# A change to a kernel

A Trainium2 kernel in Tile for eight cores. Each change is traced through the code before it is run; then its result is given, and at the end why.

## The inputs

From the reference program:

~~~python
kernel_name = 'mk_vit_tower_cls_d1_tok_img768_r4_6aee12'
~~~

The reference program's inputs, by name, type and shape, before any split over the cores:

~~~text
x: bfloat16 [64, 3, 224, 224]
cls_tok: bfloat16 [1, 1, 192]
L0_tok_ln1_g: bfloat16 [768]
L0_tok_ln1_b: bfloat16 [768]
L0_tok_W_proj: bfloat16 [768, 192]
L0_tok_b_proj: bfloat16 [192]
L0_tok_ln2_g: bfloat16 [192]
L0_tok_ln2_b: bfloat16 [192]
L0_tok_pos_embedding: bfloat16 [1, 197, 192]
L0_tok_cls_token: bfloat16 [1, 1, 192]
L0_attn_qkv_w: bfloat16 [2304, 192]
L0_attn_proj_w: bfloat16 [192, 768]
L0_attn_proj_b: bfloat16 [192]
L0_attn_tab_kv: bfloat16 [30, 64]
L0_attn_tab_kh: bfloat16 [30, 64]
L0_attn_tab_vv: bfloat16 [30, 64]
L0_attn_tab_vh: bfloat16 [30, 64]
L0_ffn_w_fc_sh: bfloat16 [192, 192]
L0_ffn_w_proj_sh: bfloat16 [192, 192]
L0_ffn_w1: bfloat16 [8, 192, 192]
L0_ffn_w2: bfloat16 [8, 192, 192]
L0_ffn_router_w: bfloat16 [8, 192]
L0_ffn_balance_bias: bfloat16 [8]
~~~

## The kernel

This version passes the check below.

~~~python
import numpy as np
import ml_dtypes
import concourse.bass as bass
import concourse.tile as tile
from concourse import mybir
BF = mybir.dt.bfloat16
FH = mybir.dt.float16
F32 = mybir.dt.float32
I32 = mybir.dt.int32
U32 = mybir.dt.uint32
ALU = mybir.AluOpType
ACT = mybir.ActivationFunctionType
AX = mybir.AxisListType
EPS = 1e-5
NI = 8
N = 198
T = NI * N
D = 192
H = 12
QT = 99
SCALE = 0.125
def input_shard_spec():
    return {"x": (("core_a", "core_b", "hbm"), None, None, None)}
def _consts():
    ident = np.eye(128, dtype=np.float32)
    t = np.arange(N)
    r = t - 1
    oh = np.zeros((29, N), np.float32)
    for a in range(15):
        oh[a] = (r // 14 == a) & (t >= 1)
    for a in range(14):
        oh[15 + a] = (r % 14 == a) & (t >= 1)
    ohv = np.concatenate([oh, np.ones((1, N), np.float32)], 0)
    return ident, oh, ohv.T.copy()
def kernel(tc, ins, outs):
    nc = tc.nc
    out = outs[0]
    bf = ml_dtypes.bfloat16
    ident_np, oh_np, ohv_np = _consts()
    ident_d = nc.inline_tensor(ident_np.astype(bf), name="c_ident")
    oh_d = nc.inline_tensor(np.concatenate([np.tile(oh_np, (1, 24)), np.zeros((35, 24 * N), np.float32)]).astype(bf), name="c_oh")
    zero_d = nc.inline_tensor(np.zeros((35, 9504), bf), name="c_zero")
    ohv_d = nc.inline_tensor(np.ascontiguousarray(np.broadcast_to(
        ohv_np.reshape(2, QT, 1, 30).transpose(1, 0, 2, 3), (QT, 2, H, 30))).reshape(QT, -1).astype(bf), name="c_ohv")
    iota_d = nc.inline_tensor(np.arange(8, dtype=np.float32).reshape(1, 8), name="c_iota")
    A = lambda name: ins[name][:]
    x = ins["x"][:]
    with tc.sbuf_pool(name="persist", bufs=1) as pp, \
            tc.tile_pool(name="dram", bufs=1, space=bass.MemoryType.DRAM) as dp, \
            tc.psum_pool(name="ps", bufs=1) as psp:
        def bank(shape, dt=F32):
            return psp.tile(shape, dt, tag="m", bufs=4, name="m")
        def bank2():
            return psp.tile([128, 2, 512], F32, tag="s", bufs=2, name="s")
        ident = pp.tile([128, 128], BF, name="ident")
        identh = pp.tile([128, 128], FH, name="identh")
        xT = pp.tile([128, 2, T], FH, name="xT")
        bigA = pp.tile([128, 10752], BF, name="bigA")
        bigB = pp.tile([112, 11520], BF, name="bigB")
        bigC = pp.tile([128, 6336], BF, name="bigC")
        OT = bigA[:, 0:6 * T].rearrange("p (t n) -> p t n", t=6)
        OTb = bigC[0:90].rearrange("p (t n) -> p t n", t=4)
        UT = pp.tile([128, 2, 2, 2, 180], BF, name="UT")
        Zt = bigB[0:90].rearrange("p (a g s d) -> p a g s d", a=2, g=2, s=15)
        pT = pp.tile([128, 6, D], BF, name="pT")
        w1s = pp.tile([96, 2, 8 * D], BF, name="w1s")
        wsh = pp.tile([96, 2, 256], BF, name="wsh")
        w2s = pp.tile([128, 12, D], BF, name="w2s")
        w2sh = pp.tile([128, 2, D], BF, name="w2sh")
        rwT = pp.tile([96, 2, 8], BF, name="rwT")
        idc = pp.tile([97, 2, 96], BF, name="idc")
        bb8 = pp.tile([QT, 8], BF, name="bb8")
        iota = pp.tile([QT, 8], F32, name="iota")
        ones = pp.tile([128, 128], BF, name="ones")
        nc.vector.memset(ones[:], 1.0)
        rl_all = pp.tile([QT, 16, 12], F32, name="rl_all")
        epst = pp.tile([128, 1], F32, name="epst")
        nc.vector.memset(epst[:], EPS)
        nc.scalar.preload_act_table_set("natural_log_exp_and_others")
        def rstd(dst, mv):
            np_ = dst.shape[0]
            nc.scalar.activation(dst, mv, ACT.Ln, bias=epst[0:np_])
            nc.scalar.activation(dst, dst, ACT.Exp, scale=-0.5)
        Bd = [dp.tile([15, H, T], BF, name=f"Bd{i}") for i in range(2)]
        Zd = [dp.tile([H, 30, D], BF, name=f"Zd{i}") for i in range(2)]
        h0D = dp.tile([NI, N, D], F32, name="h0D")
        cD = dp.tile([4, 8, 396], BF, name="cD")
        pb_pool = tc.sbuf_pool(name="pb", bufs=1)
        pbp = pb_pool.__enter__()
        wT = pbp.tile([128, 2, 2304], BF, name="wT")
        QQ = pbp.tile([128, 2 * H * 396], BF, name="QQ")
        Qs = [QQ[:, i * H * 396:(i + 1) * H * 396].rearrange("p (h n) -> p h n", h=H) for i in range(2)]
        Ks = [pbp.tile([128, H, 396], BF, name=f"K{i}") for i in range(2)]
        VV = pbp.tile([128, 3 * 2 * H * 94], BF, name="VV")
        Pt = [pbp.tile([128, 2, 396], BF, name=f"P{i}") for i in range(4)]
        Vs = [VV[:, i * 2 * H * 94:(i + 1) * 2 * H * 94].rearrange("p (t h d) -> p t h d", t=2, h=H) for i in range(3)]
        with tc.sbuf_pool(name="pa", bufs=1) as pa:
            img = bigA[0:112].rearrange("p (c f) -> p c f", c=3)
            W = bigC[:, 3456:4608].rearrange("p (a c d) -> p a c d", a=2, c=3)
            g1 = pa.tile([128, 2, 3], BF, name="g1")
            b1 = pa.tile([128, 2, 3], BF, name="b1")
            bp = pa.tile([1, D], BF, name="bp")
            def load_img(c):
                nc.sync.dma_start(out=img[:, c], in_=x[:, c].rearrange("b (h p) w -> b h (p w)", h=14))
            load_img(0)
            nc.scalar.dma_start(out=ident[:], in_=ident_d[:])
            nc.sync.dma_start(out=W, in_=A("L0_tok_W_proj").rearrange("(a f c) d -> f a c d", a=2, c=3))
            nc.scalar.dma_start(out=g1[:], in_=A("L0_tok_ln1_g").rearrange("(a f c) -> f a c", a=2, c=3))
            nc.scalar.dma_start(out=b1[:], in_=A("L0_tok_ln1_b").rearrange("(a f c) -> f a c", a=2, c=3))
            nc.gpsimd.dma_start(out=bp[:], in_=A("L0_tok_b_proj").unsqueeze(0))
            load_img(1)
            load_img(2)
            b2 = pa.tile([112, D], BF, name="b2")
            nc.gpsimd.dma_start(out=b2[:], in_=A("L0_tok_ln2_b").partition_broadcast(112))
            g2 = pa.tile([112, D], BF, name="g2")
            nc.gpsimd.dma_start(out=g2[:], in_=A("L0_tok_ln2_g").partition_broadcast(112))
            pos = A("L0_tok_pos_embedding")
            cls = pa.tile([2, D], BF, name="cls")
            nc.gpsimd.dma_start(out=cls[0:1], in_=A("cls_tok")[0])
            nc.gpsimd.dma_start(out=cls[1:2], in_=A("L0_tok_cls_token")[0])
            cadd = pa.tile([2, D], BF, name="cadd")
            nc.vector.memset(cadd[:], 0.0)
            nc.gpsimd.dma_start(out=cadd[1:2], in_=pos[0, 0:1, :])
            tabs = pa.tile([60, 2, 64], BF, name="tabs")
            tabv = pa.tile([60, 2, 64], BF, name="tabv")
            for dst, kv, kh in ((tabs, "L0_attn_tab_kv", "L0_attn_tab_kh"), (tabv, "L0_attn_tab_vv", "L0_attn_tab_vh")):
                nc.gpsimd.dma_start(out=dst[0:30, 0], in_=A(kv))
                nc.gpsimd.dma_start(out=dst[30:60, 0], in_=A(kh))
            t0 = pa.tile([96, 2, 64], BF, name="t0")
            nc.gpsimd.dma_start(out=t0[:, 0], in_=A("L0_attn_tab_vv")[0].partition_broadcast(96))
            nc.gpsimd.dma_start(out=t0[:, 1], in_=A("L0_attn_tab_vh")[0].partition_broadcast(96))
            pb = pa.tile([96, 2], BF, name="pb")
            nc.gpsimd.dma_start(out=pb[:], in_=A("L0_attn_proj_b").rearrange("(k p) -> p k", p=96))
            rwn = pa.tile([8, D], BF, name="rwn")
            nc.gpsimd.dma_start(out=rwn[:], in_=A("L0_ffn_router_w")[:, :])
            nc.gpsimd.dma_start(out=bb8[:], in_=A("L0_ffn_balance_bias").partition_broadcast(QT))
            nc.gpsimd.dma_start(out=iota[:], in_=iota_d[0].partition_broadcast(QT))
            posb = pa.tile([112, 14, D], BF, name="posb")
            nc.sync.dma_start(
                out=posb[:], in_=pos[0, 1:197, :].rearrange("(h w) d -> h (w d)", h=14).unsqueeze(0).to_broadcast([NI, 14, 14 * D]))
            qkvn = bigC[:, 0:3456].rearrange("p (t c) -> p t c", t=18)
            qv = A("L0_attn_qkv_w").rearrange("(t p) c -> p t c", p=128)
            for q in range(3):
                nc.sync.dma_start(out=qkvn[:, q * 6:q * 6 + 6], in_=qv[:, q * 6:q * 6 + 6])
            pwn = bigC[0:96, 4608:6144].rearrange("p (k e) -> p k e", k=2)
            nc.sync.dma_start(out=pwn, in_=A("L0_attn_proj_w").rearrange("(k p) e -> p k e", p=96))
            ohv = pa.tile([QT, 2, H, 30], BF, name="ohv")
            nc.sync.dma_start(out=ohv[:].rearrange("p t h a -> p (t h a)"), in_=ohv_d[:, :])
            nc.sync.dma_start(out=xT[96:128].bitcast(BF).rearrange("p k n -> p (k n)"), in_=zero_d[0:32, 0:2 * T])
            nc.sync.dma_start(out=wT[96:128].rearrange("p k n -> p (k n)"), in_=zero_d[0:32, 0:4608])
            for i in range(2):
                nc.sync.dma_start(out=Ks[i][64:128].rearrange("p h n -> p (h n)"), in_=oh_d[:, :])
            nc.vector.memset(wsh[:], 0.0)
            nc.vector.memset(w2sh[64:128, 1], 0.0)
            nc.vector.memset(UT[96:128], 0.0)
            for k in range(2):
                nc.sync.dma_start(out=w1s[:, k].rearrange("p (e h) -> p e h", e=8),
                                  in_=A("L0_ffn_w1").rearrange("e (k p) h -> k p e h", p=96)[k])
            nc.sync.dma_start(out=wsh[:, :, 0:D], in_=A("L0_ffn_w_fc_sh").rearrange("(k p) h -> p k h", p=96))
            nc.sync.dma_start(out=w2s[:], in_=A("L0_ffn_w2").rearrange("e h c -> (e h) c").rearrange("(m p) c -> p m c", p=128))
            nc.sync.dma_start(out=w2sh[:, 0], in_=A("L0_ffn_w_proj_sh")[0:128, :])
            nc.sync.dma_start(out=w2sh[0:64, 1], in_=A("L0_ffn_w_proj_sh")[128:192, :])
            jj = [(a, c) for c in range(3) for a in range(2)]
            Wg = pa.tile([128, 6, D], F32, name="Wg")
            Wgb = pa.tile([128, 6, D], FH, name="Wgb")
            Wc = pa.tile([128, 6, D + 1], FH, name="Wc")
            onesh = pa.tile([128, 128], FH, name="onesh")
            nc.vector.tensor_copy(onesh[:], ones[:])
            nc.gpsimd.memset(Wc[:, :, D:D + 1], 1.0)
            imv = img.rearrange("p c (y w q) -> p c w y q", y=16, q=16)
            imr = bigB[:, 0:10752].rearrange("p (w c f) -> p w c f", w=14, c=3)
            nc.vector.tensor_copy(imr[:, :, 0].rearrange("p w (y q) -> p w y q", q=16), imv[:, 0])
            nc.vector.tensor_copy(identh[:], ident[:])
            nc.vector.tensor_copy(imr[:, :, 1].rearrange("p w (y q) -> p w y q", q=16), imv[:, 1])
            nc.vector.tensor_copy(imr[:, :, 2].rearrange("p w (y q) -> p w y q", q=16), imv[:, 2])
            for j, (a, c) in enumerate(jj):
                nc.vector.tensor_scalar(Wg[:, j], W[:, a, c], g1[:, a, c:c + 1], None, ALU.mult)
            nc.scalar.copy(Wgb[:], Wg[:])
            bW = pa.tile([112, D], F32, name="bW")
            def fold():
                ps = bank([128, 512])
                for j in range(6):
                    nc.tensor.matmul(ps[:, 0:D], onesh[:], Wgb[:, j], start=j == 0, stop=j == 5)
                for j, (a, c) in enumerate(jj):
                    nc.tensor.matmul(ps[0:112, D:2 * D], b1[:, a, c:c + 1].to_broadcast([128, 112]), W[:, a, c], start=j == 0, stop=False)
                nc.tensor.matmul(ps[0:112, D:2 * D], ones[0:1, 0:112], bp[:], start=False, stop=True)
                nc.vector.tensor_copy(bW[:], ps[0:112, D:2 * D])
                for j in range(6):
                    nc.vector.scalar_tensor_tensor(Wc[:, j, 0:D], ps[:, 0:D], -1.0 / 768, Wg[:, j], ALU.mult, ALU.add)
            imf = imr.rearrange("p w c f -> p w (c f)")
            st1 = pa.tile([112, 14, 2, 6], F32, name="st1")
            mv1 = pa.tile([112, 14, 2], F32, name="mv1")
            Y = VV[0:112, 0:5376].bitcast(F32).rearrange("p (w d) -> p w d", w=14)
            st2 = pa.tile([112, 14, 6], F32, name="st2")
            mv2 = pa.tile([112, 14, 2], F32, name="mv2")
            st3 = pa.tile([112, 14, 6], F32, name="st3")
            mv3 = pa.tile([112, 14, 2], F32, name="mv3")
            rs1 = pa.tile([112, 14], F32, name="rs1")
            rs2 = pa.tile([112, 14], F32, name="rs2")
            rs3 = pa.tile([112, 14], F32, name="rs3")
            nm = pa.tile([112, 14], F32, name="nm")
            sq = pa.tile([112, 14], F32, name="sq")
            sx = pa.tile([112, 14], F32, name="sx")
            junk = pa.tile([112, 768], BF, name="junk")
            posf = QQ[0:112, 0:5376].bitcast(F32).rearrange("p (w d) -> p w d", w=14)
            xl = QQ[0:112, 5376:8064].bitcast(FH).rearrange("p (w d) -> p w d", w=14)
            nc.gpsimd.tensor_tensor(posf, posb[:], b2[:].unsqueeze(1).to_broadcast([112, 14, D]), ALU.add)
            for i in range(4):
                nc.gpsimd.memset(Pt[i][96:128], 0.0)
            xf_ = xT[:].rearrange("p k (i t) -> p k i t", i=NI)
            xv_ = xT[0:96].rearrange("p k (i t) -> p k i t", i=NI)
            groups = ((0, 4), (4, 8), (8, 12), (12, 14))
            pyvs = {}
            last = {}
            def after(f):
                with tc.issue_after(last["v"].ins), tc.issue_after(last["p"].ins):
                    f()
            def s1(g):
                w0, w1_ = groups[g]
                nw = w1_ - w0
                na = (1, 1, 3, 2)[g]
                py = bank2()
                pyv = pyvs[g] = py[0:112].rearrange("p a (b f) -> p (a b) f", b=2)
                xws = []
                def tr(w):
                    pt = bank([128, 6, 112], BF)
                    for j, (a, c) in enumerate(jj):
                        nc.tensor.transpose(pt[:, j], imr[:, w, c, a * 128:(a + 1) * 128], ident[0:112, 0:112])
                    xw = pa.tile([128, 6, 112], BF, name="xw", bufs=4)
                    nc.scalar.copy(xw[:], pt[:])
                    xws.append(xw)
                def mm(w):
                    for j in range(6):
                        last["p"] = nc.tensor.matmul(pyv[:, w - w0, 0:D + 1], xws[w - w0][:, j], Wc[:, j], start=j == 0, stop=j == 5)
                    if w - w0 >= na:
                        for a in range(2):
                            nc.vector.bn_stats(st1[:, w, a], imf[:, w, a * 384:(a + 1) * 384])
                        nc.vector.bn_aggr(mv1[:, w], st1[:, w].rearrange("p a s -> p (a s)"))
                    else:
                        nc.scalar.activation(junk[:], imf[:, w], ACT.Square, accum_out=sq[:, w:w + 1])
                tr(w0)
                tr(w0 + 1)
                if g == 0:
                    tr(w0 + 2)
                    tr(w0 + 3)
                    fold()
                for w in range(w0, w1_):
                    if g and w + 2 < w1_:
                        tr(w + 2)
                    mm(w)
                wa = slice(w0, w0 + na)
                nc.vector.tensor_scalar(sx[:, wa], pyv[:, 0:na, D], 1.0 / 768, None, ALU.mult)
                nc.vector.tensor_tensor(sx[:, wa], sx[:, wa], sx[:, wa], ALU.mult)
                last["v"] = nc.vector.scalar_tensor_tensor(mv1[:, wa, 1], sq[:, wa], 1.0 / 768, sx[:, wa], ALU.mult, ALU.subtract)
                rstd(rs1[:, w0:w1_], mv1[:, w0:w1_, 1])
            def s2(g):
                w0, w1_ = groups[g]
                ws = slice(w0, w1_)
                for w in range(w0, w1_):
                    nc.vector.scalar_tensor_tensor(Y[:, w], pyvs[g][:, w - w0, 0:D], rs1[:, w:w + 1], bW[:], ALU.mult, ALU.add)
                    nc.vector.bn_stats(st2[:, w], Y[:, w])
                    nc.vector.bn_aggr(mv2[:, w], st2[:, w])
                rstd(rs2[:, ws], mv2[:, ws, 1])
                if g < 2:
                    last["v"] = nc.vector.scalar_tensor_tensor(nm[:, ws], mv2[:, ws, 0], -1.0, rs2[:, ws], ALU.mult, ALU.mult)
                    for w in range(w0, w1_):
                        nc.scalar.activation(Y[:, w], Y[:, w], ACT.Identity, scale=rs2[:, w:w + 1], bias=nm[:, w:w + 1])
                    nc.gpsimd.tensor_tensor(Y[:, ws], Y[:, ws], g2[:].unsqueeze(1).to_broadcast([112, w1_ - w0, D]), ALU.mult)
                    nc.gpsimd.tensor_tensor(Y[:, ws], Y[:, ws], posf[:, ws], ALU.add)
                else:
                    for w in range(w0, w1_):
                        nc.vector.scalar_tensor_tensor(Y[:, w], Y[:, w], mv2[:, w, 0:1], g2[:], ALU.subtract, ALU.mult)
                        last["v"] = nc.vector.scalar_tensor_tensor(Y[:, w], Y[:, w], rs2[:, w:w + 1], posf[:, w], ALU.mult, ALU.add)
            def s3(g):
                w0, w1_ = groups[g]
                nw = w1_ - w0
                ws = slice(w0, w1_)
                for w in range(w0, w1_):
                    nc.vector.bn_stats(st3[:, w], Y[:, w])
                    nc.vector.bn_aggr(mv3[:, w], st3[:, w])
                rstd(rs3[:, ws], mv3[:, ws, 1])
                last["v"] = nc.vector.scalar_tensor_tensor(nm[:, ws], mv3[:, ws, 0], -1.0, rs3[:, ws], ALU.mult, ALU.mult)
                for w in range(w0, w1_):
                    nc.scalar.activation(xl[:, w], Y[:, w], ACT.Identity, scale=rs3[:, w:w + 1], bias=nm[:, w:w + 1])
            def s4(g):
                w0, w1_ = groups[g]
                nw = w1_ - w0
                ws = slice(w0, w1_)
                for k in range(2):
                    pt = bank([128, 4, 112], FH)
                    for w in range(w0, w1_):
                        nc.tensor.transpose(pt[0:96, w - w0], xl[:, w, k * 96:(k + 1) * 96], identh[0:112, 0:112])
                    for b in range(2):
                        o = xv_[:, k, b * 4:b * 4 + 4, 2:198].rearrange("p i (h w) -> p i h w", w=14)[:, :, :, ws]
                        s_ = pt[0:96, 0:nw].rearrange("p w (i h) -> p i h w", i=NI)[:, b * 4:b * 4 + 4]
                        nc.scalar.copy(o, s_)
            def prep_cls():
                cf = pa.tile([2, D], F32, name="cf")
                cb = pa.tile([2, D], FH, name="cb")
                cs = pa.tile([2, 6], F32, name="cs")
                cm = pa.tile([2, 2], F32, name="cm")
                cr = pa.tile([2, 1], F32, name="cr")
                nc.vector.tensor_tensor(cf[:], cls[:], cadd[:], ALU.add)
                nc.sync.dma_start(out=h0D[:, 0:2].rearrange("i t d -> t i d"), in_=cf[:].unsqueeze(1).to_broadcast([2, NI, D]))
                nc.vector.bn_stats(cs[:], cf[:])
                nc.vector.bn_aggr(cm[:], cs[:])
                rstd(cr[:], cm[:, 1:2])
                nc.vector.tensor_scalar(cb[:], cf[:], cm[:, 0:1], cr[:], ALU.subtract, ALU.mult)
                return cb
            def prep_cls2(cb):
                pc = bank([128, 2, 2], FH)
                for k in range(2):
                    nc.tensor.transpose(pc[0:96, k], cb[:, k * 96:(k + 1) * 96], identh[0:2, 0:2])
                for k in range(2):
                    nc.vector.tensor_copy(xv_[:, k, :, 0:2], pc[0:96, k].unsqueeze(1).to_broadcast([96, NI, 2]))
            def prep_w(k, q):
                def f():
                    pt = bank([128, 6, 128], BF)
                    for t in range(6):
                        nc.tensor.transpose(pt[0:96, t], qkvn[:, q * 6 + t, k * 96:(k + 1) * 96], ident[:])
                    (nc.vector.tensor_copy if k else nc.scalar.copy)(wT[0:96, k, q * 768:(q + 1) * 768], pt[0:96].rearrange("p t f -> p (t f)"))
                return f
            tabT = []
            def prep_tab():
                for s, tb in enumerate((tabs, tabv)):
                    nc.vector.tensor_copy(tb[:, 1], tb[:, 0])
                    pt = bank([128, 64], BF)
                    nc.tensor.transpose(pt[:, 0:60], tb[:].rearrange("p a b -> p (a b)"), ident[0:60, 0:60])
                    bd = pa.tile([128, 2, 60], BF, name=f"bd{s}")
                    nc.gpsimd.memset(bd[:], 0.0)
                    tz = pa.tile([128, 2], F32, name=f"tz{s}")
                    nc.vector.tensor_copy(tz[:], pt[:, 0:60].rearrange("p (a r) -> p a r", a=2)[:, :, 0])
                    for hh in range(2):
                        pr = slice(hh * 64, hh * 64 + 64)
                        for a in range(2):
                            nc.vector.tensor_scalar(bd[pr, hh, a * 30:(a + 1) * 30], pt[pr, a * 30:(a + 1) * 30],
                                                    tz[pr, a:a + 1], None, ALU.subtract)
                    tabT.append(bd)
            def prep_u(k, g):
                def f():
                    pu = bank([128, 3, 2, 60])
                    for t in range(3):
                        nc.tensor.matmul(pu[0:96, t].rearrange("p a r -> p (a r)"), qkvn[:, g * 3 + t, k * 96:(k + 1) * 96],
                                         tabT[0][:].rearrange("p a r -> p (a r)"), start=True, stop=True)
                    for a in range(2):
                        (nc.scalar.copy if a else nc.vector.tensor_copy)(
                            UT[0:96, k, a, g].rearrange("p (r h) -> p h r", h=6),
                            pu[0:96].rearrange("p t e r -> p (t e) r")[:, :, a * 30:(a + 1) * 30])
                return f
            def prep_p():
                for t2 in range(2):
                    pt = bank([128, 3, 2, 96], BF)
                    for t in range(3):
                        for k in range(2):
                            nc.tensor.transpose(pt[:, t, k], pwn[:, k, (t2 * 3 + t) * 128:(t2 * 3 + t + 1) * 128], ident[0:96, 0:96])
                    nc.vector.tensor_copy(pT[:, t2 * 3:t2 * 3 + 3], pt[:].rearrange("p t k c -> p t (k c)"))
            zs = pa.tile([120, 6, D], BF, name="zs")
            def prep_z():
                for t2 in range(3):
                    pz = bank([128, 2, D])
                    for e in range(2):
                        nc.tensor.matmul(pz[0:120, e], tabT[1][:].rearrange("p a r -> p (a r)"), pT[:, t2 * 2 + e], start=True, stop=True)
                    (nc.scalar.copy if t2 % 2 else nc.vector.tensor_copy)(zs[:, t2 * 2:t2 * 2 + 2], pz[0:120])
                for hh in range(2):
                    for a in range(2):
                        nc.sync.dma_start(
                            out=Zd[a][:].rearrange("(t e) r c -> r e t c", e=2)[:, hh],
                            in_=zs[hh * 60 + a * 30: hh * 60 + a * 30 + 30])
            def prep_r():
                pr8 = bank([128, 2, 8], BF)
                for k in range(2):
                    nc.tensor.transpose(pr8[0:96, k], rwn[:, k * 96:(k + 1) * 96], ident[0:8, 0:8])
                nc.vector.tensor_copy(rwT[:], pr8[0:96])
            def prep_c():
                ps_ = pa.tile([96, 2, 64], F32, name="ps_")
                for k in range(2):
                    nc.vector.tensor_reduce(ps_[:, k], pwn[:, k].rearrange("p (h d) -> p d h", d=64), axis=AX.X, op=ALU.add)
                tsum = pa.tile([96, 64], F32, name="tsum")
                nc.vector.tensor_tensor(tsum[:], t0[:, 0], t0[:, 1], ALU.add)
                nc.vector.tensor_tensor(ps_[:], ps_[:], tsum[:].unsqueeze(1).to_broadcast([96, 2, 64]), ALU.mult)
                cst = pa.tile([96, 2], F32, name="cst")
                csb = pa.tile([96, 2, 97], BF, name="csb")
                nc.vector.tensor_reduce(cst[:], ps_[:], axis=AX.X, op=ALU.add)
                nc.vector.tensor_tensor(cst[:], cst[:], pb[:], ALU.add)
                nc.vector.tensor_copy(csb[:, :, 0:96], ident[0:96, 0:96].unsqueeze(1).to_broadcast([96, 2, 96]))
                nc.vector.tensor_copy(csb[:, :, 96], cst[:])
                pt = bank([128, 2, 96], BF)
                for k in range(2):
                    nc.tensor.transpose(pt[0:97, k], csb[:, k], ident[0:96, 0:96])
                nc.vector.tensor_copy(idc[:], pt[0:97])
            Bs = pa.tile([90, 2, 2, T], BF, name="Bs")
            nc.gpsimd.memset(Bs[:].rearrange("p a g (i t) -> p (a g) i t", i=NI)[:, :, :, 0:1], 0.0)
            def uw(a, g, k, c0):
                return UT[:, k, a, g, (15 - c0) * 6:(15 - c0) * 6 + (15 - a) * 6]
            def bias(a, g, c0s, ev):
                na = (15 - a) * 6
                bv = Bs[:, a, g].rearrange("p (i t) -> p i t", i=NI)
                pq = bank([128, 4, NI, 14])
                nq = len(c0s)
                for gi, c0 in enumerate(c0s):
                    for k in range(2):
                        if a == 0:
                            rhs = xf_[:, k, :, 1 + c0 * 14:15 + c0 * 14]
                        else:
                            rhs = xf_[:, k, :, 1:197].rearrange("p i (j c) -> p i j c", c=14)[:, :, :, c0]
                        nc.tensor.matmul(pq[0:na, gi], uw(a, g, k, c0), rhs, start=k == 0, stop=k == 1)
                if a == 0:
                    dst = bv[0:na, :, 1 + c0s[0] * 14:1 + c0s[0] * 14 + nq * 14].rearrange("p i (c j) -> p i c j", j=14)
                    src = pq[0:na, 0:nq].rearrange("p c i j -> p i c j")
                else:
                    step = c0s[1] - c0s[0]
                    dst = bv[0:na, :, 1:197].rearrange("p i (j c) -> p i j c", c=14)[:, :, :, c0s[0]:c0s[-1] + 1:step]
                    src = pq[0:na, 0:nq].rearrange("p c i j -> p i j c")
                ev(dst, src)
            def bias_last(a, g):
                na = (15 - a) * 6
                bv = Bs[:, a, g].rearrange("p (i t) -> p i t", i=NI)
                pq = bank([128, NI])
                c0 = 14 if a == 0 else 0
                for k in range(2):
                    nc.tensor.matmul(pq[0:na], uw(a, g, k, c0), xf_[:, k, :, 197], start=k == 0, stop=k == 1)
                nc.vector.tensor_copy(bv[0:na, :, 197], pq[0:na])
                nc.sync.dma_start(out=Bd[a][0:15 - a, g * 6:(g + 1) * 6], in_=Bs[0:na, a, g])
            def bias1(q):
                c0s = ((1, 2, 3, 4), (5, 6, 7, 8), (9, 10, 11, 12), (0, 13))[q]
                for g in range(2):
                    bias(1, g, c0s, (nc.vector.tensor_copy, nc.scalar.copy)[g])
            s1(0)
            s1(1)
            after(prep_tab)
            after(prep_w(0, 0))
            after(prep_w(1, 0))
            s2(0)
            s1(2)
            after(prep_u(0, 0))
            after(prep_u(1, 0))
            s2(1)
            with tc.issue_after(last["v"].ins):
                s3(0)
            with tc.issue_after(last["v"].ins):
                cb = prep_cls()
            after(prep_w(0, 1))
            after(prep_w(1, 1))
            s1(3)
            after(prep_u(0, 1))
            after(prep_u(1, 1))
            s4(0)
            s2(2)
            with tc.issue_after(last["v"].ins):
                s3(1)
            after(prep_w(0, 2))
            after(prep_w(1, 2))
            s2(3)
            s4(1)
            bias1(0)
            s3(2)
            after(prep_p)
            after(lambda: prep_cls2(cb))
            s4(2)
            bias1(1)
            s3(3)
            after(prep_z)
            after(prep_r)
            s4(3)
            nc.sync.dma_start(out=h0D[:, 2:198].rearrange("i (h w) d -> i h (w d)", w=14), in_=Y.rearrange("p w d -> p (w d)"))
            nc.sync.dma_start(out=QQ[93:128], in_=zero_d[:, :])
            nc.sync.dma_start(out=VV[99:128], in_=zero_d[0:29, 0:6768])
            for i in range(3):
                nc.gpsimd.tensor_copy(Vs[i][0:QT, :, :, 64:94], ohv[:])
            for g in range(2):
                for q in range(4):
                    bias(0, g, tuple(range(q * 4, min(q * 4 + 4, 14))), (nc.vector.tensor_copy, nc.scalar.copy)[q % 2])
                bias_last(0, g)
            bias1(2)
            bias1(3)
            bias_last(1, 0)
            bias_last(1, 1)
            after(prep_c)
        pz_pool = tc.sbuf_pool(name="pz", bufs=1, side="right")
        pz = pz_pool.__enter__()
        bT = [pz.tile([97, 2, T], BF, name=f"bT{a}") for a in range(2)]
        cnt = pz.tile([QT, 4], F32, name="cnt")
        cntb = pz.tile([QT, 1], BF, name="cntb")
        good = pz.tile([QT, 2, 192], F32, name="good")
        okf = pz.tile([1, 1], I32, name="okf")
        nc.gpsimd.memset(bT[0][96:97], 1.0)
        for a in range(2):
            nc.gpsimd.memset(bT[a][0:96].rearrange("p k (i t) -> p k i t", i=NI)[:, :, :, 0:1], 0.0)
        def bias_rows(pr):
            cols = slice(pr * 396, (pr + 1) * 396)
            nc.sync.dma_start(out=Qs[pr % 2][64:79], in_=Bd[0][:, :, cols])
            nc.sync.dma_start(out=Qs[pr % 2][79:93], in_=Bd[1][0:14, :, cols])
        def qk(pr, j):
            cols = slice(pr * 396, (pr + 1) * 396)
            m = (j // 2) + 6 * (j % 2)
            pm = bank([128, 512])
            for k in range(2):
                nc.tensor.matmul(pm[:, 0:396], wT[:, k, m * 128:(m + 1) * 128], xT[:, k, cols], start=k == 0, stop=k == 1)
            dst = (Qs if m < 6 else Ks)[pr % 2]
            jh = (m % 6) * 2
            nc.vector.tensor_copy(dst[0:64, jh], pm[0:64, 0:396])
            nc.scalar.copy(dst[0:64, jh + 1], pm[64:128, 0:396])
        def val(im, i):
            kt, vh = divmod(i, 2)
            t0_ = im * N + kt * QT
            pv = bank([128, 6, 64])
            for k in range(2):
                nc.tensor.matmul(pv[0:QT].rearrange("p h d -> p (h d)"), xT[:, k, t0_:t0_ + QT],
                                 wT[:, k, 1536 + vh * 384:1536 + (vh + 1) * 384], start=k == 0, stop=k == 1)
            (nc.vector.tensor_copy if vh else nc.scalar.copy)(Vs[im % 3][0:QT, kt, vh * 6:(vh + 1) * 6, 0:64], pv[0:QT])
        Ps = {}
        Oms = [pbp.tile([QT, 2, 768], BF, name=f"Om{i}") for i in range(2)]
        Obs = [pbp.tile([QT, 2, 2, 30, 6], BF, name=f"Ob{i}") for i in range(2)]
        def scores(n):
            im, hp = divmod(n, 6)
            pr, e = divmod(im, 2)
            Q, K = Qs[pr % 2], Ks[pr % 2]
            S = bank2()
            for s in range(2):
                for kt in range(2):
                    nc.tensor.matmul(S[0:QT, s, kt * N:(kt + 1) * N],
                                     K[:, hp * 2 + s, e * N + kt * QT:e * N + (kt + 1) * QT],
                                     Q[:, hp * 2 + s, e * N:(e + 1) * N], start=True, stop=True)
            P = Ps[n] = Pt[n % 4]
            nc.scalar.activation(P[0:QT], S[0:QT, :, 0:396], ACT.Exp, scale=SCALE)
        def values(n):
            im, hp = divmod(n, 6)
            V, P = Vs[im % 3], Ps[n]
            Om, Ob = Oms[im % 2], Obs[im % 2]
            po = bank([128, 2, 2, 94])
            for qt in range(2):
                for s in range(2):
                    for kt in range(2):
                        nc.tensor.matmul(po[0:QT, qt, s], P[:, s, kt * N + qt * QT:kt * N + (qt + 1) * QT],
                                         V[:, kt, hp * 2 + s, :], start=kt == 0, stop=kt == 1)
            rl = rl_all[:, im * 2:im * 2 + 2, hp * 2:hp * 2 + 2]
            nc.vector.reciprocal(rl, po[0:QT, :, :, 93])
            nc.vector.tensor_tensor(
                Om[:, :, hp * 128:(hp + 1) * 128].rearrange("p q (h d) -> p q h d", d=64), po[0:QT, :, :, 0:64],
                rl.unsqueeze(3).to_broadcast([QT, 2, 2, 64]), ALU.mult)
            g, h6 = divmod(hp * 2, 6)
            nc.vector.tensor_tensor(
                Ob[:, :, g, :, h6:h6 + 2].rearrange("p q a h -> p q h a"), po[0:QT, :, :, 64:94],
                rl.unsqueeze(3).to_broadcast([QT, 2, 2, 30]), ALU.mult)
        def flip(im, qt):
            Om, Ob = Oms[im % 2], Obs[im % 2]
            tok = slice(im * N + qt * QT, im * N + (qt + 1) * QT)
            pt = bank([128, 10, 100], BF)
            for t in range(6):
                nc.tensor.transpose(pt[:, t, 0:QT], Om[:, qt, t * 128:(t + 1) * 128], ident[0:QT, 0:QT])
            for a in range(2):
                for g in range(2):
                    nc.tensor.transpose(pt[0:90, 6 + a * 2 + g, 0:QT],
                                        Ob[:, qt, g, a * 15:a * 15 + 15].rearrange("p a h -> p (a h)"), ident[0:QT, 0:QT])
            (nc.vector.tensor_copy if qt else nc.scalar.copy)(OT[:, :, tok], pt[:, 0:6, 0:QT])
            (nc.scalar.copy if qt else nc.vector.tensor_copy)(OTb[:, :, tok], pt[0:90, 6:10, 0:QT])
        bias_rows(0)
        with tc.manual_schedule(engines={mybir.EngineType.PE}):
            for a in range(2):
                for g in range(2):
                    na = 15 - a
                    zd = Zd[a][:]
                    src = bass.AP(zd.tensor, zd.offset + (g * 6 * 30 + 1 + a) * D, [[D, na], [30 * D, 6], [1, na * D]])
                    zt = nc.sync.dma_start(out=Zt[0:na * 6, a, g, 0:na].rearrange("p s c -> p (s c)"), in_=src)
                    tc.keep_in_program_order(zt)
            for j in range(12):
                qk(0, j)
            for i in range(4):
                val(0, i)
            scores(0)
            for n in range(48):
                im, hp = divmod(n, 6)
                if n % 12 == 0 and n < 36:
                    bias_rows(n // 12 + 1)
                if n < 47:
                    scores(n + 1)
                if n < 36:
                    qk(n // 12 + 1, n % 12)
                if im < 7 and hp < 4:
                    val(im + 1, hp)
                if im and hp in (1, 2):
                    flip(im - 1, hp - 1)
                values(n)
            flip(7, 0)
            flip(7, 1)
        def value_bias():
            for a in range(2):
                na = (15 - a) * 6
                bv = bT[a][0:96].rearrange("p k (i t) -> p k i t", i=NI)
                for mh in range(2):
                    mc = slice(mh * 96, (mh + 1) * 96)
                    def zw(c0, g):
                        return Zt[0:na, a, g, 14 - a - c0, mc]
                    def ot(g):
                        return OTb[0:na, a * 2 + g].rearrange("p (i t) -> p i t", i=NI)
                    for q in range(4):
                        nq = 4 if q < 3 else 2
                        pq = bank([128, 4, NI, 14])
                        for gi in range(nq):
                            c0 = q * 4 + gi
                            for g in range(2):
                                if a == 0:
                                    rhs = ot(g)[:, :, 1 + c0 * 14:15 + c0 * 14]
                                else:
                                    rhs = ot(g)[:, :, 1:197].rearrange("p i (j c) -> p i j c", c=14)[:, :, :, c0]
                                nc.tensor.matmul(pq[0:96, gi], zw(c0, g), rhs, start=g == 0, stop=g == 1)
                        if a == 0:
                            dst = bv[:, mh, :, 1 + q * 56:1 + q * 56 + nq * 14].rearrange("p i (c j) -> p i c j", j=14)
                            src = pq[0:96, 0:nq].rearrange("p c i j -> p i c j")
                        else:
                            dst = bv[:, mh, :, 1:197].rearrange("p i (j c) -> p i j c", c=14)[:, :, :, q * 4:q * 4 + nq]
                            src = pq[0:96, 0:nq].rearrange("p c i j -> p i j c")
                        (nc.vector.tensor_copy if q % 2 else nc.scalar.copy)(dst, src)
                    c0 = 14 if a == 0 else 0
                    pq = bank([128, NI])
                    for g in range(2):
                        nc.tensor.matmul(pq[0:96], zw(c0, g), ot(g)[:, :, 197], start=g == 0, stop=g == 1)
                    nc.vector.tensor_copy(bv[:, mh, :, 197], pq[0:96])
        rlv = rl_all[:].rearrange("p t h -> p (t h)")
        nc.vector.tensor_scalar(good[:, 0], rlv, 1e-30, None, ALU.is_ge)
        nc.vector.scalar_tensor_tensor(good[:, 1], rlv, 1e30, good[:, 0], ALU.is_le, ALU.mult)
        nc.vector.tensor_reduce(cnt[:, 0:1], good[:, 1], axis=AX.X, op=ALU.add)
        nc.vector.tensor_copy(cntb[:], cnt[:, 0:1])
        pk = bank([128, 8])
        nc.tensor.matmul(pk[0:1, 0:1], cntb[:], ones[0:QT, 0:1], start=True, stop=True)
        nc.vector.tensor_copy(okf[:], pk[0:1, 0:1])
        value_bias()
        okv = nc.values_load(okf[0:1, 0:1], min_val=0, max_val=QT * 192)
        with tc.If(okv < QT * 192):
            P2 = pz.tile([QT, 2, 2, N], BF, name="P2")
            mx = pz.tile([QT, 2, 2], F32, name="mx")
            def scores_max(n):
                im, hp = divmod(n, 6)
                pr, e = divmod(im, 2)
                Q, K = Qs[pr % 2], Ks[pr % 2]
                S = bank2()
                for s in range(2):
                    for qt in range(2):
                        nc.tensor.matmul(S[0:QT, s, qt * N:(qt + 1) * N],
                                         Q[:, hp * 2 + s, e * N + qt * QT:e * N + (qt + 1) * QT],
                                         K[:, hp * 2 + s, e * N:(e + 1) * N], start=True, stop=True)
                    nc.vector.tensor_reduce(mx[:, s], S[0:QT, s, 0:2 * N].rearrange("p (q k) -> p q k", q=2), axis=AX.X, op=ALU.max)
                nc.vector.tensor_scalar(mx[:], mx[:], -SCALE, None, ALU.mult)
                P = Ps[n] = Pt[n % 4]
                pt = bank([128, 2, 2, 2, 100], BF)
                for s in range(2):
                    for qt in range(2):
                        nc.scalar.activation(P2[:, s, qt], S[0:QT, s, qt * N:(qt + 1) * N], ACT.Exp,
                                             bias=mx[:, s, qt:qt + 1], scale=SCALE)
                        for kt in range(2):
                            nc.tensor.transpose(pt[0:QT, s, kt, qt, 0:QT], P2[:, s, qt, kt * QT:(kt + 1) * QT], ident[0:QT, 0:QT])
                    nc.vector.tensor_copy(P[0:QT, s].rearrange("p (k q n) -> p k q n", k=2, q=2), pt[0:QT, s, :, :, 0:QT])
            for pr in range(4):
                bias_rows(pr)
                for j in range(12):
                    qk(pr, j)
                for im in (2 * pr, 2 * pr + 1):
                    for i in range(4):
                        val(im, i)
                    for hp in range(6):
                        scores_max(im * 6 + hp)
                        values(im * 6 + hp)
                    flip(im, 0)
                    flip(im, 1)
            value_bias()
        pb_pool.__exit__(None, None, None)
        with tc.sbuf_pool(name="pc", bufs=1) as pc_:
            mine = [pc_.tile([QT, 2, D], BF, name=f"mine{c}") for c in range(8)]
            every = [pc_.tile([QT, 8, 2, D], BF, name=f"every{c}") for c in range(8)]
            h1 = pc_.tile([QT, 16, D], F32, name="h1")
            nc.sync.dma_start(out=h1[:].rearrange("p (i e) d -> p i (e d)", e=2), in_=h0D[:].rearrange("i (p e) d -> p i (e d)", e=2))
            fr = {}
            def proj(ch):
                st = pc_.tile([QT, 4, 6], F32, name="st", bufs=2)
                mv = pc_.tile([QT, 4, 2], F32, name="mv", bufs=2)
                rs = pc_.tile([QT, 4], F32, name="rs", bufs=2)
                nmr = pc_.tile([QT, 4], F32, name="nmr", bufs=2)
                x2 = pc_.tile([QT, 4, D], FH, name="x2", bufs=2)
                for t2 in range(2):
                    po = bank([128, 2, D])
                    b0 = (ch * 2 + t2) * N
                    for e in range(2):
                        gs = slice(b0 + e, b0 + N, 2)
                        for t in range(6):
                            nc.tensor.matmul(po[0:QT, e], OT[:, t, gs], pT[:, t], start=t == 0, stop=False)
                        for a in range(2):
                            for k in range(2):
                                kk = 96 if a else 97
                                nc.tensor.matmul(po[0:QT, e, k * 96:(k + 1) * 96], bT[a][0:kk, k, gs], idc[0:kk, k],
                                                 start=False, stop=a + k == 2)
                    hv = h1[:, ch * 4 + t2 * 2:ch * 4 + t2 * 2 + 2]
                    nc.vector.tensor_tensor(hv, po[0:QT], hv, ALU.add)
                    for e in range(2):
                        tt = t2 * 2 + e
                        nc.vector.bn_stats(st[:, tt], h1[:, ch * 4 + tt])
                        nc.vector.bn_aggr(mv[:, tt], st[:, tt])
                rstd(rs[:], mv[:, :, 1])
                nc.vector.scalar_tensor_tensor(nmr[:], mv[:, :, 0], -1.0, rs[:], ALU.mult, ALU.mult)
                for tt in range(4):
                    nc.scalar.activation(x2[:, tt], h1[:, ch * 4 + tt], ACT.Identity, scale=rs[:, tt:tt + 1], bias=nmr[:, tt:tt + 1])
                fr[ch] = [x2]
            def route(ch):
                x2 = fr[ch][0]
                x2T = pc_.tile([96, 2, 4, QT], FH, name="x2T", bufs=2)
                pt = bank([128, 2, 4, 100], FH)
                for tt in range(4):
                    for k in range(2):
                        nc.tensor.transpose(pt[0:96, k, tt, 0:QT], x2[:, tt, k * 96:(k + 1) * 96], identh[0:QT, 0:QT])
                nc.vector.tensor_copy(x2T[:], pt[0:96, :, :, 0:QT])
                pr_ = bank([128, 4, 8])
                for tt in range(4):
                    for k in range(2):
                        nc.tensor.matmul(pr_[0:QT, tt], x2T[:, k, tt], rwT[:, k], start=k == 0, stop=k == 1)
                sg = pc_.tile([QT, 4, 8], F32, name="sg", bufs=2)
                nc.scalar.activation(sg[:], pr_[0:QT], ACT.Exp, scale=-1.0)
                nc.vector.tensor_scalar(sg[:], sg[:], 1.0, None, ALU.add)
                nc.vector.reciprocal(sg[:], sg[:])
                sb = pc_.tile([QT, 4, 8], F32, name="sb", bufs=2)
                nc.vector.tensor_tensor(sb[:], sg[:], bb8[:].unsqueeze(1).to_broadcast([QT, 4, 8]), ALU.add)
                m8 = pc_.tile([QT, 4, 8], F32, name="m8", bufs=2)
                ix = pc_.tile([QT, 4, 8], U32, name="ix", bufs=2)
                for tt in range(4):
                    nc.vector.max(m8[:, tt], sb[:, tt])
                for tt in range(4):
                    nc.vector.max_index(ix[:, tt], m8[:, tt], sb[:, tt])
                xf = pc_.tile([QT, 4, 2], F32, name="xf", bufs=2)
                nc.vector.tensor_copy(xf[:], ix[:, :, 0:2])
                mk = pc_.tile([QT, 2, 4, 8], F32, name="mk", bufs=2)
                for s in range(2):
                    nc.vector.tensor_tensor(mk[:, s], iota[:].unsqueeze(1).to_broadcast([QT, 4, 8]),
                                            xf[:, :, s].unsqueeze(2).to_broadcast([QT, 4, 8]), ALU.is_equal)
                nc.vector.tensor_tensor(mk[:, 0], mk[:, 0], mk[:, 1], ALU.add)
                nc.vector.tensor_tensor(mk[:, 0], mk[:, 0], sg[:], ALU.mult)
                sm = pc_.tile([QT, 4], F32, name="sm", bufs=2)
                nc.vector.tensor_reduce(sm[:], mk[:, 0], axis=AX.X, op=ALU.add)
                nc.vector.tensor_scalar(sm[:], sm[:], 1e-20, None, ALU.add)
                nc.vector.reciprocal(sm[:], sm[:])
                cw = pc_.tile([QT, 4, 8], BF, name="cw", bufs=2)
                nc.vector.tensor_tensor(cw[:], mk[:, 0], sm[:].unsqueeze(2).to_broadcast([QT, 4, 8]), ALU.mult)
                fr[ch] = [x2T[:].rearrange("p k t n -> p k (t n)"), cw]
            def spread(ch):
                cw = fr[ch][1]
                pt = bank([128, 4, 100], BF)
                for tt in range(4):
                    nc.tensor.transpose(pt[0:8, tt, 0:QT], cw[:, tt], ident[0:QT, 0:QT])
                cT = pc_.tile([8, 4, QT], BF, name="cT", bufs=2)
                nc.vector.tensor_copy(cT[:], pt[0:8, :, 0:QT])
                nc.sync.dma_start(out=cD[ch], in_=cT[:].rearrange("p t n -> p (t n)"))
                cbc = pc_.tile([128, 4, 3, 396], BF, name="cbc", bufs=2)
                cv = cD[ch].rearrange("(m e) n -> e m n", e=2)
                nc.sync.dma_start(out=cbc[:, :, 0], in_=cv[0].partition_broadcast(128))
                nc.sync.dma_start(out=cbc[0:64, :, 1], in_=cv[0].partition_broadcast(64))
                nc.sync.dma_start(out=cbc[64:128, :, 1], in_=cv[1].partition_broadcast(64))
                nc.sync.dma_start(out=cbc[:, :, 2], in_=cv[1].partition_broadcast(128))
                fr[ch][1] = cbc[:].rearrange("p m r n -> p (m r) n")
            def fc1(ch, hs, mp):
                x2v = fr[ch][0]
                pf = bank2()
                for s in range(2):
                    m = mp * 2 + s
                    for k in range(2):
                        lw = w1s[:, k, m * 128:(m + 1) * 128] if m < 12 else wsh[:, k, (m - 12) * 128:(m - 11) * 128]
                        nc.tensor.matmul(pf[:, s, 0:396], lw, x2v[:, k], start=k == 0, stop=k == 1)
                hr = pc_.tile([128, 2, 396], BF, name="hr", bufs=3)
                nc.scalar.activation(hr[:], pf[:, :, 0:396], ACT.Relu)
                hv = hs[:, mp * 2:mp * 2 + 2]
                if mp in (6, 1, 4):
                    nc.scalar.activation(hv, hr[:], ACT.Square)
                else:
                    nc.vector.tensor_tensor(hv, hr[:], hr[:], ALU.mult)
            def gate(ch, hs, mp):
                hv = hs[:, mp * 2:mp * 2 + 2]
                (nc.gpsimd if mp in (0, 2) else nc.vector).tensor_tensor(hv, hv, fr[ch][1][:, mp * 2:mp * 2 + 2], ALU.mult)
            def fc2(ch, hs):
                for t2 in range(2):
                    po = bank([128, 2, D])
                    for e in range(2):
                        tt = t2 * 2 + e
                        ts_ = slice(tt * QT, (tt + 1) * QT)
                        for m_, m in enumerate((12, 13) + tuple(range(12))):
                            rw = w2s[:, m] if m < 12 else w2sh[:, m - 12]
                            nc.tensor.matmul(po[0:QT, e], hs[:, m, ts_], rw, start=m_ == 0, stop=m_ == 13)
                    im = ch * 2 + t2
                    nc.vector.tensor_tensor(mine[im][:], po[0:QT], h1[:, im * 2:im * 2 + 2], ALU.add)
            ov = out[:, :, :].rearrange("(r i) (p e) d -> i p r (e d)", r=8, e=2)
            with tc.collective(replica_groups=[list(range(8))], shared_outs=[e[:] for e in every], sems=8) as cc:
                def send(im):
                    cc.remote_dma_broadcast_einops(every[im][:], mine[im][:], remote_sem=cc.sems[im], repeat="R p t d -> S p R t d")
                def store(im):
                    cc.wait_inc(cc.sems[im], 16, acquire=[every[im][:]])
                    nc.sync.dma_start(out=ov[im], in_=every[im][:].rearrange("p r t d -> p r (t d)"))
                with tc.manual_schedule(engines={mybir.EngineType.PE, mybir.EngineType.SP}):
                    proj(0)
                    proj(1)
                    route(0)
                    for ch in range(4):
                        hs = pc_.tile([128, 14, 396], BF, name="hs", bufs=1)
                        for i, mp in enumerate((6, 0, 1, 2, 3, 4, 5)):
                            fc1(ch, hs, mp)
                            if i == 2 and ch == 0:
                                spread(0)
                            if i == 3 and ch < 3:
                                route(ch + 1)
                        for mp in range(6):
                            gate(ch, hs, mp)
                        if ch < 2:
                            proj(ch + 2)
                        if ch < 3:
                            spread(ch + 1)
                        fc2(ch, hs)
                        send(ch * 2)
                        send(ch * 2 + 1)
                        if ch == 2:
                            for im in range(4):
                                store(im)
                    for im in range(4, 8):
                        store(im)
        pz_pool.__exit__(None, None, None)
~~~

## The check

Each version is built for the chip and then run in the instruction-level simulator with its race detector on. The run must end, and the outputs must be finite and agree with the reference within bounds. A version can fail by a data race, a semaphore race, a deadlock, NaN or inf, wrong values, a read of memory that it has not written, or a refusal by the build. The simulator fills memory that was never written with NaN and refuses most reads of bytes that still belong to an earlier tile. Tile gives a tile its slot at its first write; tiles of one tag take their slots in the order in which the code first writes them, while other ready work may be reordered; a deadlock over slots is found when the kernel is built. The race detector takes semaphore waits and drains, with what follows from them, as order. Queue order serves between TensorE's matmuls and transposes, except in the row-tile case below; on another engine it does not order a compute instruction's write after an earlier compute instruction's read, whatever the distance. It also counts as data races, when nothing orders them, two engines on one PSUM bank and 32-partition quadrant, reads included; two matmuls from different row tiles of one tiling mode into one bank and quadrant; and two Pool instructions in which different Q7 cores both read or both write the same 16 partitions, the cores being counted from each operand's start partition. A wait on an engine's compute instruction covers its earlier compute instructions. Most reads of SBUF or PSUM bytes last written under another tensor's name are refused, padding included.

## Change 1, to the kernel above

~~~diff
--- before.py
+++ after.py
@@ -479,9 +479,12 @@
         pz_pool = tc.sbuf_pool(name="pz", bufs=1, side="right")
         pz = pz_pool.__enter__()
         bT = [pz.tile([97, 2, T], BF, name=f"bT{a}") for a in range(2)]
+        h1 = pz.tile([QT, 16, D], F32, name="h1")
+        h1_load = nc.sync.dma_start(out=h1[:].rearrange("p (i e) d -> p i (e d)", e=2), in_=h0D[:].rearrange("i (p e) d -> p i (e d)", e=2))
+        tc.keep_in_program_order(h1_load)
         cnt = pz.tile([QT, 4], F32, name="cnt")
         cntb = pz.tile([QT, 1], BF, name="cntb")
-        good = pz.tile([QT, 2, 192], F32, name="good")
+        good = pbp.tile([QT, 2, 192], F32, name="good")
         okf = pz.tile([1, 1], I32, name="okf")
         nc.gpsimd.memset(bT[0][96:97], 1.0)
         for a in range(2):
@@ -627,8 +630,8 @@
         value_bias()
         okv = nc.values_load(okf[0:1, 0:1], min_val=0, max_val=QT * 192)
         with tc.If(okv < QT * 192):
-            P2 = pz.tile([QT, 2, 2, N], BF, name="P2")
-            mx = pz.tile([QT, 2, 2], F32, name="mx")
+            P2 = pbp.tile([QT, 2, 2, N], BF, name="P2")
+            mx = pbp.tile([QT, 2, 2], F32, name="mx")
             def scores_max(n):
                 im, hp = divmod(n, 6)
                 pr, e = divmod(im, 2)
@@ -667,15 +670,13 @@
         with tc.sbuf_pool(name="pc", bufs=1) as pc_:
             mine = [pc_.tile([QT, 2, D], BF, name=f"mine{c}") for c in range(8)]
             every = [pc_.tile([QT, 8, 2, D], BF, name=f"every{c}") for c in range(8)]
-            h1 = pc_.tile([QT, 16, D], F32, name="h1")
-            nc.sync.dma_start(out=h1[:].rearrange("p (i e) d -> p i (e d)", e=2), in_=h0D[:].rearrange("i (p e) d -> p i (e d)", e=2))
             fr = {}
             def proj(ch):
                 st = pc_.tile([QT, 4, 6], F32, name="st", bufs=2)
                 mv = pc_.tile([QT, 4, 2], F32, name="mv", bufs=2)
                 rs = pc_.tile([QT, 4], F32, name="rs", bufs=2)
                 nmr = pc_.tile([QT, 4], F32, name="nmr", bufs=2)
-                x2 = pc_.tile([QT, 4, D], FH, name="x2", bufs=2)
+                x2 = pc_.tile([QT, 4, D], FH, name="x2", bufs=3)
                 for t2 in range(2):
                     po = bank([128, 2, D])
                     b0 = (ch * 2 + t2) * N
@@ -770,9 +771,9 @@
                     nc.vector.tensor_tensor(hv, hr[:], hr[:], ALU.mult)
             def gate(ch, hs, mp):
                 hv = hs[:, mp * 2:mp * 2 + 2]
-                (nc.gpsimd if mp in (0, 2) else nc.vector).tensor_tensor(hv, hv, fr[ch][1][:, mp * 2:mp * 2 + 2], ALU.mult)
-            def fc2(ch, hs):
-                for t2 in range(2):
+                (nc.gpsimd if mp in (0, 1, 2) else nc.vector).tensor_tensor(hv, hv, fr[ch][1][:, mp * 2:mp * 2 + 2], ALU.mult)
+            def fc2(ch, hs, t2):
+                if True:
                     po = bank([128, 2, D])
                     for e in range(2):
                         tt = t2 * 2 + e
@@ -793,26 +794,26 @@
                     proj(0)
                     proj(1)
                     route(0)
+                    proj(2)
+                    spread(0)
+                    proj(3)
                     for ch in range(4):
                         hs = pc_.tile([128, 14, 396], BF, name="hs", bufs=1)
                         for i, mp in enumerate((6, 0, 1, 2, 3, 4, 5)):
                             fc1(ch, hs, mp)
-                            if i == 2 and ch == 0:
-                                spread(0)
                             if i == 3 and ch < 3:
                                 route(ch + 1)
                         for mp in range(6):
                             gate(ch, hs, mp)
-                        if ch < 2:
-                            proj(ch + 2)
+                        fc2(ch, hs, 0)
                         if ch < 3:
                             spread(ch + 1)
-                        fc2(ch, hs)
+                        if ch:
+                            store(ch * 2 - 2)
+                            store(ch * 2 - 1)
+                        fc2(ch, hs, 1)
                         send(ch * 2)
                         send(ch * 2 + 1)
-                        if ch == 2:
-                            for im in range(4):
-                                store(im)
-                    for im in range(4, 8):
-                        store(im)
+                    store(6)
+                    store(7)
         pz_pool.__exit__(None, None, None)
~~~

### Trace

**Step 1. The diff, hunk by hunk.**
- `h1` (QT partitions, 16·192·4 = 12288 B) moves from `pc_` to `pz`. Its load from `h0D` moves before attention, with `tc.keep_in_program_order(h1_load)`.
- `good` (1536 B) moves from `pz` to `pbp`; `P2` (1584 B) and `mx` (16 B) move likewise, inside the `If`.
- The old `h1` tile and load are removed.
- Tag `x2` goes from 2 to 3 slots of 1536 B.
- `gate` sends mp 1 to gpsimd as well as 0 and 2.
- `fc2` takes `t2`, one PSUM bank of tag `m` per call.
- `proj(2)`, `spread(0)` and `proj(3)` move before the channel loop.
- `spread(ch+1)` and two stores sit between the halves of `fc2`; stores run one channel behind, and 6 and 7 come last.

**Step 2. Space while attention runs.** `persist` sums to 256+256+6336+21504+23040+12672+2880+2304+6144+1024+4608+768+32+384+16+32+256+768+4 = 83284 B. `pb` is 9216+19008+19008+13536+6336+6144+2880 = 76128 B, and with `good`, `P2` and `mx` 79264 B. `pz` is 12672+12288+16+2+4 = 24982 B. The total is 187530 B, against about 208 KiB usable. `pa` adds about 47 KB before `pz` opens; even with the whole of `pb` reserved, 83284+79264+47000 is about 209.5 KB, roughly 3 KB under the limit. Summed in bytes, `pa` is: small inputs through `rwn` 3100, `posb` 5376, `ohv` 1440, `Wg`/`Wgb`/`Wc` 9228, `onesh`+`bW` 1024, statistics 2016, `junk` 1536, `xw` 5376, cls tiles 1192, `bd`/`tz` 496, `zs` 2304, prep_c tiles 1164, `Bs` 12672, which is 46924. The total is 209472 B, leaving about 3,400 B for padding.

**Step 3. Space in the last phase.** `pc_` is: `mine` 6144, `every` 49152, st/mv/rs/nmr 320, `x2` 4608, `x2T` 3168, route's small tiles 1760, `cT` 1584, `cbc` 19008, `hr` 4752, `hs` 11088, giving 101584 B. With 83284 and 24982 that is 209850 B. The old layout had `pc_` at 101584−1536+12288 = 112336 and `pz` at 15830, so 211450 B. The new sum is 1600 B smaller and about 3,000 B below the limit.

**Step 4. Does the early `h1` load read complete data?** `h0D` rows 0:2 are written by `prep_cls` (`h0D[:, 0:2]`) and rows 2:198 by `h0D[:, 2:198]` from `Y`. Both stand earlier in the code. The Trainium skill says two DMAs are not ordered by sharing a queue, so a completion wait is needed. Both go through tile `h0D`, so Tile records the read after write and waits for both. No later line writes `h0D`. All 99 partitions and 16·192 columns of `h1` are filled under that name.

**Step 5. Can `h1` lie on live bytes?** `pz` is on the right, from about 188 KB up; `pa` could reach about 197 KB and was closed just before. The overlap is an ordinary release dependency: the load must wait for the `pa` tiles there. Could that wait close a circle on SP? The users of `pa`, including the `bias_last` stores to `Bd` and the `Zd` stores, all stand earlier in code, and none needs `h1` or attention. Pinning the load to program order only puts it behind earlier SP work. No circle forms. The same call is made on `zt` inside a `manual_schedule` block, while this one stands outside any; its definition is not printed, so whether it is legal there stays open.

**Step 6. `good`, `P2`, `mx` in `pbp`.** Tiles `Oms` and `Obs` are likewise created from `pbp` after `pz` opens, so the pool may still take tiles. The last read of `good` is the `tensor_reduce` into `cnt`; the last uses of `P2` and `mx` are inside the `If`. All precede `pb_pool.__exit__`. `every` may take those bytes on remote writes, but it is in `shared_outs`, whose handshake follows the release of the local bytes.

**Step 7. Three `x2` slots.** `proj(0)` takes slot 0, `proj(1)` slot 1, and `route(0)` reads slot 0. `proj(2)` takes slot 2. `proj(3)` needs slot 0, freed by `route(0)`'s transposes, which come earlier on PE. Then `route(1)`, `route(2)` and `route(3)` read slots 1, 2 and 0. Two slots would have locked: `proj(3)`'s tile would have waited for `route(1)`, and PE would have stood in `fc1` behind it only if it depended on that result; with three the question falls away. The `st`, `mv`, `rs` and `nmr` tiles die within their `proj`.

**Step 8. Other rotating tags.** `x2T`: ch 0 slot 0, ch 1 slot 1; `route(2)` in trip ch=1 takes slot 0, whose last reader `fc1(0, hs, 5)` is done in PE order. `cbc`: `spread(2)` in trip 1 takes slot 0 after `gate(0, …)`. `cw`: `route(2)` needs `spread(0)`'s transposes, which are earlier. `hs` has one slot; trip ch+1 first writes it after `fc2(ch, hs, 1)`. Tag `m` rotates 4 banks, each drained by DVE or ACT without needing later PE work.

**Step 9. `fc2` halves.** t2=0 uses tt 0,1 and writes `mine[2ch]`; t2=1 uses tt 2,3 and writes `mine[2ch+1]`. Each half starts with m 12 `start=True` and stops at `m_ == 13`, in its own bank. The gates 0..5 all precede both. Both `mine` tiles are written before either send.

**Step 10. gpsimd on mp 1.** `fc1(…, 1)` squares with ScalarE, then Pool multiplies `hs[:, 2:4]` by `cbc`. Both are SBUF, bf16, starting at partition 0, so each Q7 core keeps its own 16 partitions. Ordering across ACT, Pool and PE follows from the tile `hs`.

**Step 11. Stores.** Trip 0 stores nothing. Trip 1 stores 0,1 (sent in trip 0); trip 2 stores 2,3; trip 3 stores 4,5; then 6,7. All eight are stored once, each on its own `cc.sems[im]` at 16, unchanged. Can the eight cores block each other? A core at `store(0)` waits for every core's `send(0)`, which on each core precedes any store, whichever queue carries it. `send(2)` of a peer needs at most `store(0)` and `store(1)`; by induction progress continues. `spread(ch+1)`'s DMAs stand ahead of the stores on SP, so `gate` in the next trip is not cut off.

**Step 12. Weighing.** No fault was found. The riskiest new access is the early `h1` load into bytes `pa` may have held, from `h0D`; it is closed by the two tracked `h0D` writes and by `pa` closing before `pz` opens. What stays open is `keep_in_program_order` outside a manual block. The forecast is that the version should pass.

Verdict before the run: it passes the check (chance of passing: 84 in 100).

### Result

The version deadlocked.

~~~text
concourse.bass_interp.DeadlockException: Deadlock detected!
Tile s_2845 (needed by I-2846, InstMatmult from kernel.py::642) is waiting for a slot of tag 's' (without tag= or offset=, a tile's tag is its name) of pool 'ps' (bufs=2); all of that tag's slots are held by s_2775, s_2810.
Tile P2_2695 (needed by I-2784, InstActivation from kernel.py::651) is waiting for a slot of tag 'P2' (without tag= or offset=, a tile's tag is its name) of pool 'pb' (bufs=1); all of that tag's slots are held by P2_140.
If the tiles on a line above must be live at the same time, raise bufs= for their tag or give some of them another tag.
Core 0, ins I-2785, InstMatmult from kernel.py::654 deadlocked waiting for instruction I-2784, InstActivation from kernel.py::651 to complete in instruction I-2785
Core 0, ins I-2786, InstMatmult from kernel.py::654 deadlocked waiting for instruction I-2784, InstActivation from kernel.py::651 to complete in instruction I-2786
Core 0, ins I-2786, InstMatmult from kernel.py::654 deadlocked waiting for instruction I-2785, InstMatmult from kernel.py::654 to start in instruction I-2786
Core 0, ins I-2787, InstActivation from kernel.py::651 deadlocked waiting for instruction I-2784, InstActivation from kernel.py::651 to start in instruction I-2787
Core 0, ins I-2788, InstMatmult from kernel.py::654 deadlocked waiting for instruction I-2785, InstMatmult from kernel.py::654 to start in instruction I-2788
Core 0, ins I-2789, InstMatmult from kernel.py::654 deadlocked waiting for instruction I-2788, Ins
~~~

## Trying a fix

The second line of the message names P2_2695, wanted by activation I-2784, with the only slot of tag 'P2' in pool 'pb' held by P2_140. A tile's tag defaults to its name, and `Pt = [pbp.tile(..., name=f"P{i}") ...]` already makes a "P2" there: `Pt[2]`. The change moved the fallback's `P2` from `pz` to `pbp`, so both share one slot. `Pt[2]` is used again inside the `If`, by `Pt[n % 4]` at n = 2, so its release follows the first write of the new `P2`, which needs that release: a circle. The two S tiles, s_2775 and s_2810, likely stay held behind the blocked exponentials, which explains the first line. The repair must supply a separate tag. A new name does so and keeps the move; `good` and `mx` match no other name in `pb`.

~~~diff
--- before.py
+++ after.py
@@ -631,5 +631,5 @@
         okv = nc.values_load(okf[0:1, 0:1], min_val=0, max_val=QT * 192)
         with tc.If(okv < QT * 192):
-            P2 = pbp.tile([QT, 2, 2, N], BF, name="P2")
+            P2 = pbp.tile([QT, 2, 2, N], BF, name="Pmax")
             mx = pbp.tile([QT, 2, 2], F32, name="mx")
             def scores_max(n):
~~~

Tag "Pmax" has its own slot, so the first exponential no longer waits for `Pt[2]`, and the S tiles drain. The shared slot had hidden 1584 B: `pb` now really reaches 79264 B, and with `persist` and `pa` the total is 209472 B, 3520 B under the limit before padding. The last phase is unchanged. A fault in the reordered channel loop could still be hidden, but its slots and store order recount cleanly, so a pass is likely. Chance of passing: 86 in 100.

The patched version passed the check.

The run confirms that the new tag opens the circle, and that the kernel fits and agrees with the reference; the patched version was not run on a chip. The patch cures the fault, adds no order and gives up only 1584 B. Whether the inputs enter the `If` is not shown. Correction to "209472 B, 3520 B under the limit": `pa` is 46920 B, so 209468 B and about 3,400 B. "The repair must supply a separate tag" is too strict: the message also allows more `bufs=` for that tag, and moving only `P2` back to `pz` is another place to mend.

## Why change 1 failed

A tile without `tag=` or `offset=` has its name as its tag, and `pb` has `bufs=1`, so two tiles of one name there take turns in one slot. The message states the tag rule, and `name=f"P{i}"` over `range(4)` supplies the second "P2". Sharing works only if the earlier tile's last use precedes the later tile's first write. Before change 1 the scratch lay in `pz`, and the separate pool kept the two equal names apart.

On a chip. The build stops while the instructions are being ordered, so no program exists and nothing reaches a chip.

The trace in hindsight. The forecast was wrong. Step 6 took up `P2` in `pbp` and asked whether the pool may still take tiles and whether the last uses precede `pb_pool.__exit__`. It did not check that the name was new in `pb`, although the printed lines `name=f"P{i}"` and `Pt[n % 4]` show the clash before any run.

Step 2 shares the error: it added `P2`'s 1584 B beside the 6336 B of `Pt`, as though the slots were separate. The 79264 B sum fits only the patched version. Step 2 also miscounts the cls tiles, which are 768+384+24+8+4 = 1188 B and not 1192 B. So `pa` is 46920 B and about 3,400 B stay free before padding; nothing turns on these 4 bytes.

Step 7's sentence "Two slots would have locked" is not supported, as it hedges itself in the same breath; that case was not run. Step 5 left open whether `keep_in_program_order` is allowed outside a manual block; the patched version keeps that call and passed, so it is accepted.

To carry over. When a tile is added to a pool or moved into one, list every tag in that pool; without `tag=` or `offset=` that is the name, f-strings expanded. If the new tile's tag equals one there and the slots are too few, check whether the old tile is still used after the new one's first write.
